# A change to a kernel

A Trainium2 kernel in Tile for eight cores. Each change is traced through the code before it is run; then its result is given, and at the end why.

## The inputs

From the reference program:

~~~python
kernel_name = 'mk_xattn_ffn_d1_seqx_r2_a8d380'
~~~

The reference program's inputs, by name, type and shape, before any split over the cores:

~~~text
x: bfloat16 [2, 1024, 2048]
ctx_4096: bfloat16 [2, 2048, 2048]
L0_xattn_x1_scale: bfloat16 [1]
L0_xattn_x1_zp: bfloat16 [1]
L0_xattn_x2_scale: bfloat16 [1]
L0_xattn_x2_zp: bfloat16 [1]
L0_ffn_gate: bfloat16 [8, 16]
L0_ffn_kernel: bfloat16 [2048, 2048]
L0_ffn_bias: bfloat16 [2048]
L0_ffn_lora_A: bfloat16 [16, 32, 2048]
L0_ffn_lora_B: bfloat16 [16, 2048, 32]
L0_ffn_lora_A_shared: bfloat16 [32, 2048]
L0_ffn_lora_B_shared: bfloat16 [2048, 32]
~~~

## The kernel

This version passes the check below.

~~~python
import concourse.bass as bass
from concourse import mybir
from concourse.libnrt import CoreAddress, logical_to_physical_core_id, get_dma_mask_from_physical
ALL = ("core_a", "core_b", "hbm")
F32 = mybir.dt.float32
F16 = mybir.dt.float16
BF16 = mybir.dt.bfloat16
OP = mybir.AluOpType
ACT = mybir.ActivationFunctionType
ENG = mybir.EngineType
PSUM = bass.MemoryType.PSUM
P = 128
D = 2048
KT = 16
NCH = 4
CH = 512
EPS = 1e-5
MAGIC = 1024.0
LAG = 1
NOUT = 14
def input_shard_spec():
    return {
        "x": ("core_a", ("core_b", "hbm"), None),
        "ctx_4096": ("core_a", None, None),
        "L0_ffn_lora_A": (None, None, ALL),
        "L0_ffn_lora_B": (None, ALL, None),
        "L0_ffn_lora_A_shared": (None, ALL),
        "L0_ffn_lora_B_shared": (ALL, None),
    }
def kernel(tc, ins, outs):
    nc = tc.nc
    x = ins["x"][:, :, :].rearrange("b (m p) d -> (b m) p d", p=P)
    ctx = ins["ctx_4096"][:, :, :].rearrange("b (k p) d -> (b k) p d", p=P)
    w = ins["L0_ffn_kernel"][:, :].rearrange("(k p) (n c) -> n p k c", p=P, c=CH)
    out = outs[0][:, :, :].rearrange("b s d -> (b s) d").rearrange("(r m p) d -> m p r d", m=2, p=P)
    is0 = nc.sync.partition_id() == 0
    groups = [list(range(8))]
    with (
        tc.tile_pool(name="const", bufs=1) as cst,
        tc.tile_pool(name="main", bufs=1) as big,
        tc.tile_pool(name="acc", bufs=6, space=PSUM) as accp,
        tc.tile_pool(name="tp", bufs=2, space=PSUM) as tpp,
        tc.manual_schedule(engines={ENG.PE, ENG.DVE, ENG.Activation, ENG.SP, ENG.Pool}),
    ):
        V, S, G, T = nc.vector, nc.scalar, nc.gpsimd, nc.tensor
        off = 0
        def at(shape, dt, name):
            nonlocal off
            n = {F32: 4, F16: 2, BF16: 2}[dt]
            for s in shape[1:]:
                n *= s
            t = big.tile(shape, dt, name=name, offset=off)
            off += (n + 31) // 32 * 32
            return t
        q2 = [at([P, D], F16, f"q2_{k}") for k in range(KT)]
        w_sb = [at([P, KT, CH], BF16, f"w_{n}") for n in range(NCH)]
        minoff = off
        qns = [at([P, D], F16, f"qn_{m}") for m in range(2)]
        q1t = at([P, KT, 2 * P], F16, "q1t")
        xs = [at([P, D], BF16, f"x_{m}") for m in range(2)]
        x1 = [at([P, D], F32, f"x1_{m}") for m in range(2)]
        hoff = off
        h = [at([P, D], BF16, f"h_{m}") for m in range(2)]
        ht = at([P, KT, 2 * P], BF16, "ht")
        off = hoff
        la = at([P, 4, 256], BF16, "la")
        gm = at([P, 4, 8, 32], BF16, "gm")
        lb = at([P, 1024], BF16, "lb")
        sbt = at([P, 8, 8, 8], BF16, "sbt")
        off = 0
        recv = at([P, 7, 2, D], BF16, "recv")
        off = minoff
        mine = [at([P, D], BF16, f"mine_{m}") for m in range(2)]
        def c_(shape, dt, name):
            return cst.tile(shape, dt, name=name)
        scrow = c_([1, 4], BF16, "scrow")
        gT = c_([16, 8], BF16, "gT")
        las = c_([32, 256], BF16, "las")
        lbs = c_([P, 2, 32], BF16, "lbs")
        aeff = c_([P, KT, 64], BF16, "aeff")
        baug = c_([65, D], BF16, "baug")
        for c0, c1 in ((0, 512), (512, 1024), (1024, 2048)):
            nc.sync.dma_start(out=xs[0][:, c0:c1], in_=x[0][:, c0:c1])
        for i, (q, k) in enumerate(((nc.scalar, "x1_scale"), (nc.scalar, "x1_zp"), (G, "x2_scale"), (G, "x2_zp"))):
            k = "L0_xattn_" + k
            q.dma_start(out=scrow[:, i : i + 1], in_=ins[k][:].unsqueeze(0))
        G.dma_start(out=gT[:], in_=ins["L0_ffn_gate"][:, :].rearrange("g n -> n g"))
        nc.sync.dma_start(out=q2[0][:].bitcast(BF16), in_=ctx[0])
        nc.sync.dma_start(out=xs[1][:], in_=x[1])
        nc.sync.dma_start(out=q2[1][:].bitcast(BF16), in_=ctx[1])
        nc.sync.dma_start(out=la[:], in_=ins["L0_ffn_lora_A"][:, :, :].rearrange("(c j) r i -> (j r) c i", c=4))
        nc.sync.dma_start(out=lb[:], in_=ins["L0_ffn_lora_B"][:, :, :].rearrange("n (oh ol) r -> (n oh) (ol r)", oh=8))
        nc.sync.dma_start(out=las[:], in_=ins["L0_ffn_lora_A_shared"][:, :])
        nc.sync.dma_start(out=lbs[:], in_=ins["L0_ffn_lora_B_shared"][:, :].rearrange("(t p) r -> p t r", p=P))
        for k in range(2, KT):
            nc.sync.dma_start(out=q2[k][:].bitcast(BF16), in_=ctx[k])
            if k == 4:
                nc.sync.dma_start(out=baug[64:65, :], in_=ins["L0_ffn_bias"][:].unsqueeze(0))
        for n in range(NCH):
            for q in range(4):
                nc.sync.dma_start(out=w_sb[n][:, 4 * q : 4 * q + 4, :], in_=w[n][:, 4 * q : 4 * q + 4, :])
        ones1 = c_([1, P], BF16, "ones1")
        G.memset(ones1[:], 1.0)
        idb = c_([P, P], BF16, "idb")
        id16 = c_([P, P], F16, "id16")
        for t in (idb, id16):
            G.memset(t[:], 1.0)
            G.affine_select(out=t[:], in_=t[:], compare_op=OP.is_equal, fill=0.0, base=0, pattern=[[-1, P]], channel_multiplier=1)
        ea = c_([16, 4, P], BF16, "ea")
        eav = ea[:].rearrange("n c p -> n (c p)")
        G.memset(eav, 1.0)
        G.affine_select(out=eav, in_=eav, compare_op=OP.is_ge, fill=0.0, base=0, pattern=[[1, 512]], channel_multiplier=-32)
        G.affine_select(out=eav, in_=eav, compare_op=OP.is_ge, fill=0.0, base=31, pattern=[[-1, 512]], channel_multiplier=32)
        eb = c_([16, P], BF16, "eb")
        G.memset(eb[:], 1.0)
        G.affine_select(out=eb[:], in_=eb[:], compare_op=OP.is_ge, fill=0.0, base=0, pattern=[[1, P]], channel_multiplier=-8)
        G.affine_select(out=eb[:], in_=eb[:], compare_op=OP.is_ge, fill=0.0, base=7, pattern=[[-1, P]], channel_multiplier=8)
        epst = c_([P, 1], F32, "epst")
        V.memset(epst[:], EPS)
        magt = c_([P, 1], F32, "magt")
        V.memset(magt[:], MAGIC)
        axt = [c_([65, P], BF16, f"axt{m}") for m in range(2)]
        for m in range(2):
            V.memset(axt[m][64:65, :], 1.0)
        dmy = c_([P, 1], F32, "dmy")
        S.activation(dmy[:], epst[:], ACT.Sqrt)
        d32f = c_([P, 32], F32, "d32f")
        d8f = c_([P, 8], F32, "d8f")
        i8 = c_([32, 8, 32], BF16, "i8")
        G.tensor_copy(i8[:], idb[0:32, 0:32].unsqueeze(1).broadcast_to([32, 8, 32]))
        psc = tpp.tile([P, 4], F32, name="tp")
        T.matmul(psc[:], ones1[:], scrow[:], start=True, stop=True)
        sf = c_([P, 4], F32, "sf")
        inv = c_([P, 4], F32, "inv")
        o12 = c_([P, 4], F32, "o12")
        inv1, inv2 = inv[:, 0:1], inv[:, 2:3]
        o1, o2 = o12[:, 1:2], o12[:, 3:4]
        def bn(st, src, n):
            V.bn_stats(st[:, n, :], src[:, n * CH : (n + 1) * CH])
        def stats(st, m, pre, between=None, scale=1.0, bias=None):
            mv = c_([P, 2], F32, f"{pre}mv{m}")
            V.bn_aggr(mv[:], st[:].rearrange("p n s -> p (n s)"))
            sd = c_([P, 1], F32, f"{pre}sd{m}")
            S.activation(sd[:], mv[:, 1:2], ACT.Sqrt, bias=epst[:] if bias is None else bias, scale=scale)
            if between:
                between()
            rstd = c_([P, 1], F32, f"{pre}rs{m}")
            V.reciprocal(rstd[:], sd[:])
            return mv, rstd
        a_st = [c_([P, NCH, 6], F32, f"ast{m}") for m in range(2)]
        b_st = [c_([P, NCH, 6], F32, f"bst{m}") for m in range(2)]
        bn(a_st[0], xs[0], 0)
        bn(a_st[0], xs[0], 1)
        V.reduce_sum(d32f[:], idb[:].rearrange("p (j r) -> p r j", r=32), axis=mybir.AxisListType.X)
        V.reduce_sum(d8f[:], idb[:].rearrange("p (j o) -> p o j", o=8), axis=mybir.AxisListType.X)
        bn(a_st[0], xs[0], 2)
        S.copy(sf[:], psc[:])
        S.activation(o12[:], psc[:], ACT.Identity, bias=magt[:])
        ssq = c_([P, 2], F32, "ssq")
        S.activation(ssq[:, 0:1], psc[:, 0:1], ACT.Square)
        S.activation(ssq[:, 1:2], psc[:, 0:1], ACT.Square, scale=EPS**0.5)
        bn(a_st[0], xs[0], 3)
        ss = c_([P, 1], F32, "ss")
        no1 = c_([P, 1], F32, "no1")
        nso2 = c_([P, 1], F32, "nso2")
        nD_o1 = c_([P, 1], F32, "nD_o1")
        G.tensor_scalar(no1[:], o1, -1.0, None, OP.mult)
        G.tensor_tensor(ss[:], sf[:, 0:1], sf[:, 2:3], OP.mult)
        G.tensor_scalar(nD_o1[:], o1, -float(D), None, OP.mult)
        G.tensor_scalar(nso2[:], o2, ss[:], -1.0, OP.mult, OP.mult)
        warm = accp.tile([P, P], F32, name="acc")
        def warm_up(n):
            for _ in range(n):
                T.matmul(warm[:], idb[:], idb[:], start=True, stop=True)
        warm_up(26)
        gmb = c_([P, 8, 8], BF16, "gmb")
        rep = c_([P, 5, 8], F32, "rep")
        def gate_mats():
            psr = tpp.tile([P, 5, 8], F32, name="tp")
            for c in range(4):
                T.matmul(psr[:, c, :], ea[:, c, :], gT[:], start=True, stop=True)
            T.matmul(psr[:, 4, :], eb[:], gT[:], start=True, stop=True)
            S.copy(rep[:], psr[:])
            for c in range(4):
                G.tensor_tensor(gm[:, c], rep[:, c, :].unsqueeze(2).broadcast_to([P, 8, 32]), d32f[:].unsqueeze(1).broadcast_to([P, 8, 32]), OP.mult)
            G.tensor_tensor(gmb[:], rep[:, 4, :].unsqueeze(2).broadcast_to([P, 8, 8]), d8f[:].unsqueeze(1).broadcast_to([P, 8, 8]), OP.mult)
        H = D // 2
        rsums = [c_([P, 1], F32, f"rsum{m}") for m in range(2)]
        def clip(t):
            V.tensor_scalar(t, t, MAGIC, MAGIC + 255.0, OP.max, OP.min)
        def quant_x(m, mv, rstd):
            a = rstd
            nb = c_([P, 1], F32, f"qnb{m}")
            V.scalar_tensor_tensor(nb[:], mv[:, 0:1], a[:], o1, OP.mult, OP.subtract)
            h0, h1 = slice(0, H), slice(H, D)
            V.tensor_scalar(qns[m][:, h0], xs[m][:, h0], a[:], nb[:], OP.mult, OP.subtract)
            V.tensor_scalar(qns[m][:, h1], xs[m][:, h1], a[:], nb[:], OP.mult, OP.subtract)
            clip(qns[m][:, h0])
            clip(qns[m][:, h1])
        def xtrans(m, g, pool):
            tp = pool.tile([P, 4, P], F16, name="tp" if pool is tpp else "acc")
            for j in range(4):
                k = 4 * g + j
                T.transpose(tp[:, j, :], qns[m][:, k * P : (k + 1) * P], id16[:])
            return tp
        def xevac(m, g, tp, on_act):
            dst = q1t[:, 4 * g : 4 * g + 4, m * P : (m + 1) * P]
            if on_act:
                S.activation(dst, tp[:], ACT.Identity, bias=no1[:])
            else:
                V.tensor_scalar(dst, tp[:], o1, None, OP.subtract)
        def rowsum(m):
            S.activation(qns[m][:], qns[m][:], ACT.Copy, accum_out=rsums[m][:])
        def x1_init(m):
            ncor = c_([P, 1], F32, f"ncor{m}")
            G.tensor_scalar(ncor[:], rsums[m][:], nD_o1[:], nso2[:], OP.add, OP.mult)
            G.tensor_scalar(x1[m][:], xs[m][:], ncor[:], 1.0, OP.add, OP.mult)
        def quant_dve(k):
            V.tensor_scalar(q2[k][:], q2[k][:].bitcast(BF16), inv2, o2, OP.mult, OP.add)
        def quant_pool(k):
            G.tensor_scalar(q2[k][:], q2[k][:].bitcast(BF16), inv2, o2, OP.mult, OP.add)
        def quant_act(k):
            S.activation(q2[k][:], q2[k][:].bitcast(BF16), ACT.Identity, bias=o2, scale=inv2)
        acc0 = [accp.tile([P, CH], F32, name="acc") for n in range(NCH)]
        acc1 = {}
        def g1(ps, k, m, n):
            T.matmul(ps[:], q1t[:, k, m * P : (m + 1) * P], q2[k][:, n * CH : (n + 1) * CH], start=(k == 0), stop=(k == KT - 1))
        def g1row(k, m):
            for n in range(NCH if m == 0 else 2):
                g1(acc0[n] if m == 0 else acc1[n], k, m, n)
        def ctx0h1():
            gate_mats()
            V.reciprocal(inv[:], sf[:])
            V.tensor_scalar(q2[0][:, H:], q2[0][:, H:].bitcast(BF16), inv2, o2, OP.mult, OP.add)
        mv, rstd = stats(a_st[0], 0, "a", between=ctx0h1, scale=ssq[:, 0:1], bias=ssq[:, 1:2])
        S.activation(q2[0][:, :H], q2[0][:, :H].bitcast(BF16), ACT.Identity, bias=o2, scale=inv2)
        quant_x(0, mv, rstd)
        tps = [xtrans(0, g, tpp if g < 2 else accp) for g in range(4)]
        clip(q2[0][:, :H])
        xevac(0, 0, tps[0], True)
        clip(q2[0][:, H:])
        for g in range(1, 4):
            xevac(0, g, tps[g], True)
        quant_pool(1)
        g1row(0, 0)
        bn(a_st[1], xs[1], 0)
        bn(a_st[1], xs[1], 1)
        bn(a_st[1], xs[1], 2)
        bn(a_st[1], xs[1], 3)
        sa = c_([P, 8, 2, 64], BF16, "sa")
        sb = c_([64, 8, 256], BF16, "sb")
        psa = accp.tile([P, 2, 8, 32], F32, name="acc")
        psas = accp.tile([P, 2, 8, 32], F32, name="acc")
        psb = tpp.tile([P, 8, 8, 8], F32, name="tp")
        psbs = tpp.tile([32, 256], F32, name="tp")
        for it in range(2):
            for c in range(4):
                T.matmul(psa[:, it].rearrange("p g r -> p (g r)"), la[:, c, it * P : (it + 1) * P], gm[:, c].rearrange("p g r -> p (g r)"), start=(c == 0), stop=(c == 3))
        for ch in range(8):
            T.matmul(psb[:, ch].rearrange("p g o -> p (g o)"), lb[:, ch * P : (ch + 1) * P], gmb[:].rearrange("p g o -> p (g o)"), start=True, stop=True)
        for t in range(2):
            T.matmul(psbs[:, t * P : (t + 1) * P], lbs[:, t, :], idb[:], start=True, stop=True)
        for it in range(2):
            T.matmul(psas[:, it].rearrange("p g r -> p (g r)"), las[:, it * P : (it + 1) * P], i8[:].rearrange("q g r -> q (g r)"), start=True, stop=True)
        quant_pool(2)
        mv, rstd = stats(a_st[1], 1, "a", between=lambda: clip(q2[1][:]), scale=ssq[:, 0:1], bias=ssq[:, 1:2])
        S.copy(sbt[:], psb[:])
        S.copy(sb[32:64, 0, :], psbs[:])
        S.copy(sa[:, :, :, 0:32], psa[:].rearrange("p t g r -> p g t r"))
        S.copy(sa[:, :, :, 32:64], psas[:].rearrange("p t g r -> p g t r"))
        quant_x(1, mv, rstd)
        g1row(1, 0)
        sbv = sb[0:32].rearrange("r g (o c q) -> r c g o q", c=8, q=4)
        for q in range(4):
            G.tensor_copy(sbv[:, :, :, :, q], sbt[32 * q : 32 * q + 32])
        G.tensor_copy(sb[32:64, 1:8, :], sb[32:64, 0, :].unsqueeze(1).broadcast_to([32, 7, 256]))
        with tc.collective(replica_groups=groups, shared_outs=[aeff[:], baug[0:64, :]], sems=2) as cc:
            inc = cc.remote_dma_broadcast_einops(aeff[:].rearrange("p (s t) r -> p s (t r)", t=2), sa[:].rearrange("p g t r -> p g (t r)"), remote_sem=cc.sems[0], rearrange="R P S F -> S P R F")
            cc.wait_inc(cc.sems[0], inc, acquire=[aeff[:]])
            inc = cc.remote_dma_broadcast_einops(baug[0:64, :].rearrange("p (s f) -> p s f", s=8), sb[:], remote_sem=cc.sems[1], rearrange="R P S F -> S P R F")
            cc.wait_inc(cc.sems[1], inc, acquire=[baug[0:64, :]])
        tp0 = xtrans(1, 0, tpp)
        xevac(1, 0, tp0, True)
        tp1 = xtrans(1, 1, tpp)
        xevac(1, 1, tp1, False)
        acc1[0] = accp.tile([P, CH], F32, name="acc")
        acc1[1] = accp.tile([P, CH], F32, name="acc")
        g1row(0, 1)
        g1row(1, 1)
        clip(q2[2][:])
        tp0 = xtrans(1, 2, tpp)
        xevac(1, 2, tp0, True)
        tp1 = xtrans(1, 3, tpp)
        xevac(1, 3, tp1, False)
        quant_dve(3)
        m1k = 2
        for k in range(2, KT):
            if k > 3:
                if k % 2 == 0:
                    quant_act(k)
                else:
                    quant_dve(k)
            if k > 2:
                clip(q2[k][:])
            if k < NOUT:
                g1row(k, 0)
            if k < KT - 1:
                while m1k <= k * (KT - LAG) // KT:
                    g1row(m1k, 1)
                    m1k += 1
            if k == 8:
                rowsum(0)
                x1_init(0)
            if k == 12:
                rowsum(1)
                x1_init(1)
        for n in range(NCH):
            for k in range(NOUT, KT):
                g1(acc0[n], k, 0, n)
        def evac1(m, n, ps):
            sl = slice(n * CH, (n + 1) * CH)
            V.scalar_tensor_tensor(x1[m][:, sl], ps[:], ss[:], x1[m][:, sl], OP.mult, OP.add)
            bn(b_st[m], x1[m], n)
        def ln2(m):
            mv, rstd = stats(b_st[m], m, "b")
            nmr = c_([P, 1], F32, f"nmr{m}")
            V.scalar_tensor_tensor(nmr[:], mv[:, 0:1], -1.0, rstd[:], OP.mult, OP.mult)
            V.tensor_scalar(h[m][:, :H], x1[m][:, :H], mv[:, 0:1], rstd[:], OP.subtract, OP.mult)
            S.activation(h[m][:, H:], x1[m][:, H:], ACT.Identity, bias=nmr[:], scale=rstd[:])
        def htrans(m, g):
            tp = tpp.tile([P, 4, P], BF16, name="tp")
            for j in range(4):
                k = 4 * g + j
                T.transpose(tp[:, j, :], h[m][:, k * P : (k + 1) * P], idb[:])
            S.copy(ht[:, 4 * g : 4 * g + 4, m * P : (m + 1) * P], tp[:])
        def lora_a1(m):
            ps = tpp.tile([P, 64], F32, name="tp")
            for k in range(KT):
                T.matmul(ps[:], ht[:, k, m * P : (m + 1) * P], aeff[:, k, :], start=(k == 0), stop=(k == KT - 1))
            ax = c_([P, 64], BF16, f"ax{m}")
            S.copy(ax[:], ps[:])
            return ax
        def lora_a2(m, ax):
            tp = tpp.tile([64, P], BF16, name="tp")
            T.transpose(tp[:], ax[:], idb[:])
            V.tensor_copy(axt[m][0:64, :], tp[:])
        for n in range(NCH):
            evac1(0, n, acc0[n])
        ln2(0)
        for n in range(2):
            for k in range(m1k, KT):
                g1(acc1[n], k, 1, n)
            evac1(1, n, acc1[n])
        for n in range(2, 4):
            ps = accp.tile([P, CH], F32, name="acc")
            for k in range(KT):
                g1(ps, k, 1, n)
                if n == 3 and k % 4 == 2:
                    htrans(0, k // 4)
            evac1(1, n, ps)
        chunks = []
        def g2(m, c0, c1, hooks={}):
            n = c0 // CH
            ps = accp.tile([P, c1 - c0], F32, name="acc")
            lo, hi = c0 - n * CH, c1 - n * CH
            for k in range(KT):
                if k in hooks:
                    hooks[k]()
                T.matmul(ps[:], ht[:, k, m * P : (m + 1) * P], w_sb[n][:, k, lo:hi], start=(k == 0), stop=False)
            T.matmul(ps[:], axt[m][:], baug[:, c0:c1], start=False, stop=True)
            V.tensor_tensor(mine[m][:, c0:c1], ps[:], x1[m][:, c0:c1], OP.add)
            chunks.append((m, slice(c0, c1), 0, P))
        ax = lora_a1(0)
        ln2(1)
        g2(0, 0, 512, {12: lambda: lora_a2(0, ax)})
        g2(0, 512, 1024, {2: lambda: htrans(1, 0), 8: lambda: htrans(1, 1)})
        g2(0, 1024, 1536, {2: lambda: htrans(1, 2), 8: lambda: htrans(1, 3)})
        ax1 = lora_a1(1)
        g2(0, 1536, 2048, {6: lambda: lora_a2(1, ax1)})
        for c0 in range(0, D, 256):
            g2(1, c0, c0 + 256)
        m, sl, _, _ = chunks.pop()
        chunks += [(m, sl, 0, 64), (m, sl, 64, P)]
        with tc.collective(replica_groups=groups, shared_outs=[recv[:]], sems=len(chunks)) as cc:
            for arm in tc.SwitchCoreId([ENG.Pool], n=128):
                rank = arm.logical % 8
                base = arm.logical - rank
                tphys = logical_to_physical_core_id(base)
                tgt = CoreAddress.from_physical(tphys)
                if rank == 0:
                    cc.wait_entry_barrier(synchronizes=[recv[:]])
                    inc = 0
                    for r in range(1, 8):
                        inc += bin(get_dma_mask_from_physical(logical_to_physical_core_id(base + r), tphys)).count("1")
                    for i, (m, sl, p0, p1) in enumerate(chunks):
                        cc.wait_inc(cc.sems[i], inc, acquire=[recv[p0:p1, :, m, sl]])
                else:
                    mask = get_dma_mask_from_physical(arm.pa.phys, tphys)
                    for i, (m, sl, p0, p1) in enumerate(chunks):
                        cc.remote_dma(recv[p0:p1, rank - 1, m, sl], mine[m][p0:p1, sl], remote_sem=cc.sems[i], pid=tgt.pnc, routing_id=tgt.rid, dma_engine_mask=mask)
        for i, (m, sl, p0, p1) in enumerate(chunks):
            if p0 == 0:
                nc.sync.dma_start(out=out[m][:, 0, sl], in_=mine[m][:, sl], cond=is0)
            nc.sync.dma_start(out=out[m][p0:p1, 1:8, sl], in_=recv[p0:p1, :, m, sl], cond=is0)
~~~

## The check

Each version is built for the chip and then run in the instruction-level simulator with its race detector on. The run must end, and the outputs must be finite and agree with the reference within bounds. A version can fail by a data race, a semaphore race, a deadlock, NaN or inf, wrong values, a read of memory that it has not written, or a refusal by the build. The simulator fills memory that was never written with NaN and refuses most reads of bytes that still belong to an earlier tile. Tile gives a tile its slot at its first write; tiles of one tag take their slots in the order in which the code first writes them, while other ready work may be reordered; a deadlock over slots is found when the kernel is built. The race detector takes semaphore waits and drains, with what follows from them, as order. Queue order serves between TensorE's matmuls and transposes, except in the row-tile case below; on another engine it does not order a compute instruction's write after an earlier compute instruction's read, whatever the distance. It also counts as data races, when nothing orders them, two engines on one PSUM bank and 32-partition quadrant, reads included; two matmuls from different row tiles of one tiling mode into one bank and quadrant; and two Pool instructions in which different Q7 cores both read or both write the same 16 partitions, the cores being counted from each operand's start partition. A wait on an engine's compute instruction covers its earlier compute instructions. Most reads of SBUF or PSUM bytes last written under another tensor's name are refused, padding included.

## Change 1, to the kernel above

~~~diff
--- before.py
+++ after.py
@@ -181,6 +181,7 @@
                 T.matmul(psr[:, c, :], ea[:, c, :], gT[:], start=True, stop=True)
             T.matmul(psr[:, 4, :], eb[:], gT[:], start=True, stop=True)
             S.copy(rep[:], psr[:])
+            warm_up(18)
             for c in range(4):
                 G.tensor_tensor(gm[:, c], rep[:, c, :].unsqueeze(2).broadcast_to([P, 8, 32]), d32f[:].unsqueeze(1).broadcast_to([P, 8, 32]), OP.mult)
             G.tensor_tensor(gmb[:], rep[:, 4, :].unsqueeze(2).broadcast_to([P, 8, 8]), d8f[:].unsqueeze(1).broadcast_to([P, 8, 8]), OP.mult)
@@ -267,7 +268,6 @@
         S.copy(sbt[:], psb[:])
         S.copy(sb[32:64, 0, :], psbs[:])
         S.copy(sa[:, :, :, 0:32], psa[:].rearrange("p t g r -> p g t r"))
-        S.copy(sa[:, :, :, 32:64], psas[:].rearrange("p t g r -> p g t r"))
         quant_x(1, mv, rstd)
         g1row(1, 0)
         sbv = sb[0:32].rearrange("r g (o c q) -> r c g o q", c=8, q=4)
@@ -281,18 +281,19 @@
             cc.wait_inc(cc.sems[1], inc, acquire=[baug[0:64, :]])
         tp0 = xtrans(1, 0, tpp)
         xevac(1, 0, tp0, True)
+        S.copy(sa[:, :, :, 32:64], psas[:].rearrange("p t g r -> p g t r"))
         tp1 = xtrans(1, 1, tpp)
         xevac(1, 1, tp1, False)
-        acc1[0] = accp.tile([P, CH], F32, name="acc")
-        acc1[1] = accp.tile([P, CH], F32, name="acc")
-        g1row(0, 1)
-        g1row(1, 1)
         clip(q2[2][:])
         tp0 = xtrans(1, 2, tpp)
         xevac(1, 2, tp0, True)
         tp1 = xtrans(1, 3, tpp)
         xevac(1, 3, tp1, False)
         quant_dve(3)
+        acc1[0] = accp.tile([P, CH], F32, name="acc")
+        acc1[1] = accp.tile([P, CH], F32, name="acc")
+        g1row(0, 1)
+        g1row(1, 1)
         m1k = 2
         for k in range(2, KT):
             if k > 3:
~~~

### Trace

1. The diff by hunk.
   - Hunk 1: `warm_up(18)` is added in `gate_mats` after `S.copy(rep[:], psr[:])`. It touches PSUM tile `warm` (tag acc) and reads `idb`.
   - Hunk 2: the copy of `psas` into `sa[:, :, :, 32:64]` is removed from before `quant_x(1, ...)`.
   - Hunk 3: that same copy reappears after `xevac(1, 0, tp0, True)`. The `acc1` tiles with `g1row(0, 1)` and `g1row(1, 1)` move behind `quant_dve(3)`. Tags acc and tp are touched.

2. Hunk 1: does a later write to `warm` upset the acc slots? Tag acc has six slots.
   - First writes run: `warm`, then `xtrans(0,2)` and `xtrans(0,3)` with pool `accp`, then `acc0[0..3]`, which makes seven.
   - `gate_mats` runs inside `ctx0h1`, which is the `between` of the first `stats` call. That precedes `xtrans(0, ...)`, so `warm` still holds slot 1 and the 18 matmuls go into it.
   - The seventh tile, `acc0[3]`, waits for `warm` to be released. Its last accessor is now an earlier matmul on the same TensorE queue, so that release comes.
   - Each matmul has `start=True, stop=True` on a full 128x128 tile at one array position. No other engine reads `warm`. This place holds.

3. Hunk 3, acc slots: can the moved `acc1` tiles starve?
   - After `acc0[0..3]`, `psa` and `psas` are tiles eight and nine. They take the slots of the two transposes, which `xevac(0,2)` and `xevac(0,3)` free on ScalarE.
   - The six slots are then full. `acc1[0]` needs `psa` released by `S.copy(sa[:, :, :, 0:32], ...)`, and `acc1[1]` needs `psas` released by the moved copy.
   - The moved copy is now traced ahead of `g1row(0, 1)`, and it waits on nothing that those matmuls produce.

4. Hunk 3, tp slots: two slots.
   - `psb` and `psbs` are freed by `S.copy(sbt...)` and `S.copy(sb[32:64, 0, :]...)`.
   - `xtrans(1,0)` and `xtrans(1,1)` take them, and `xtrans(1,2)` waits for `xevac(1,0)`.
   - ScalarE order is `xevac(1,0)`, the moved copy, `xevac(1,2)`. The moved copy needs the `psas` matmuls, issued long before, and the end of earlier reads of `sa`. No cycle appears over slots.

5. Hunk 3, accumulation order: `g1row(0,1)` starts `acc1[0]` and `acc1[1]` at k=0 and `g1row(1,1)` follows with k=1. `m1k = 2` is set afterwards.
   - At k=2 the bound is 2*15//16 = 1, so nothing runs. At k=3 it is 2, so row 2 runs. At k=14 it is 13.
   - The tails from `m1k` to 15 run later. Each k occurs once, and `q1t` for k=0,1 comes from `xevac(1,0)`.

6. Hunks 2 and 3 together: who writes `sa[:, :, :, 32:64]` before its first read?
   - `sa` is `c_([P, 8, 2, 64], BF16, "sa")`, a constant-pool tile with its own name and one slot.
   - Its writers are the copy of `psa` into 0:32 and the copy of `psas` into 32:64. There is no memset.
   - The first reader is `cc.remote_dma_broadcast_einops(aeff[:]..., sa[:].rearrange("p g t r -> p g (t r)"), ...)`, which takes all 64 columns for every g and t.
   - That collective is traced before `tp0 = xtrans(1, 0, tpp)`, hence before the moved copy.

7. Could the tracked dependencies still put the copy first? Dependencies follow the traced order. The broadcast comes first, so the later ScalarE write becomes a write after a read and is held until the send has read `sa`. The block also sets `tc.manual_schedule` for all five engines. Of the two copies into `sa`, the send therefore waits only for the 0:32 copy, and the dependency forbids the repaired order. This also means the pair is ordered, not racing.

8. What do those bytes hold? No earlier tile covers them by name or offset: the explicit offsets belong to pool `main`, while `sa` is in `const`. So in each (g, t) row of 64, elements 32 to 63 are never written, on all 128 partitions of every core. The broadcast spreads them into `aeff[:, k, 32:64]`, which `lora_a1` multiplies for both m. The fill would reach `ax`, then `axt` and the output if nothing stopped it earlier.

9. Weighing: the warm-up, the slots and the accumulation order close. The send of half-written `sa` is certain on every core and comes before any use of `aeff`. NaN downstream is its consequence, so the read of unwritten memory is met first. The forecast is a failure by reading bytes of `sa` that were never written.

Verdict before the run: it reads memory that it has not written, or goes out of bounds (chance of passing: 3 in 100).

### Result

The version read memory that it had not written, or went out of bounds.

~~~text
concourse.bass_interp.WorkerFailure: Worker process crashed during simulation: 1 (exit code 1), 3 (exit code 1), 5 (exit code 1), 6 (exit code 1)
Worker 1 raised RuntimeError: Attempt to read data for sbuf tensor sa_372 (id: 82) accessed memory that's partially uninitialized
(The other workers' errors are in this exception's `raised`, and on stderr.)
~~~

## Trying a fix

Step 6 found this fault: `sa_372` in the message is tile `sa`, partially uninitialized because columns 32:64 are unwritten at the first broadcast. The write must precede the broadcast in the trace; directly before the collective still keeps the copy behind `quant_x(1, mv, rstd)` and `g1row(1, 0)`.

~~~diff
--- before.py
+++ after.py
@@ -275,4 +275,5 @@
             G.tensor_copy(sbv[:, :, :, :, q], sbt[32 * q : 32 * q + 32])
         G.tensor_copy(sb[32:64, 1:8, :], sb[32:64, 0, :].unsqueeze(1).broadcast_to([32, 7, 256]))
+        S.copy(sa[:, :, :, 32:64], psas[:].rearrange("p t g r -> p g t r"))
         with tc.collective(replica_groups=groups, shared_outs=[aeff[:], baug[0:64, :]], sems=2) as cc:
             inc = cc.remote_dma_broadcast_einops(aeff[:].rearrange("p (s t) r -> p s (t r)", t=2), sa[:].rearrange("p g t r -> p g (t r)"), remote_sem=cc.sems[0], rearrange="R P S F -> S P R F")
@@ -282,5 +283,4 @@
         tp0 = xtrans(1, 0, tpp)
         xevac(1, 0, tp0, True)
-        S.copy(sa[:, :, :, 32:64], psas[:].rearrange("p t g r -> p g t r"))
         tp1 = xtrans(1, 1, tpp)
         xevac(1, 1, tp1, False)
~~~

Both halves of `sa` are now written before the broadcast, which waits for the copies. ScalarE runs the copy before `xevac(1, 0, tp0, True)`, in the passing kernel's order, and `psas` still frees its slot for `acc1[1]`. The remaining risk is the later `acc1` rows, formerly hidden by the crash; their slots and waits form no cycle, so a pass is likely. Chance of passing: 94 in 100.

The patched version passed the check.

The pass confirms that the fault is cured; it does not say what a chip does, where the patched version was not run. The patch gives up the delay past `xevac(1, 0, tp0, True)`. "Still keeps the copy behind" holds for the trace only: ScalarE has no instruction between the two `sa` copies, so its order is the passing kernel's. Moving the collective below the late copy is another possible place.

## Why change 1 failed

The check refuses most reads of bytes that nothing has written, this send's included, and Tile takes its order from the traced code: a write traced after a read of the same bytes waits for that read. Before the change both copies into `sa` stood ahead of `quant_x(1, mv, rstd)`, and so ahead of the broadcast that sends all 64 columns.

By the code a chip would be harmed: the push would carry whatever `sa` held into `aeff[:, k, 32:64]`, and `lora_a1` multiplies it. That is not run.

The trace in hindsight. Steps 6 and 7 decided it. Step 8 says "elements 32 to 63 are never written"; the moved copy does write them, only after the broadcast has read them. The failing run reached the simulation, and a deadlock over slots is found when the kernel is built, so the build bears out the slot findings of steps 2 to 4. That run stopped at `sa` and left the accumulation order of step 5 open. The patched version keeps `warm_up(18)` and the late `g1row(0, 1)` and `g1row(1, 1)`, and its pass agrees with step 5.

To carry over. When a copy that fills part of a buffer is moved past a collective, check which columns the send reads and that every one has a writer traced before it; Tile orders a later write behind that read.
